# A change to a kernel

A Trainium2 kernel in raw Bass. Each change is traced through the code before it is run; then its result is given, and at the end why.

## The inputs

The reference program's inputs, by name, type and shape:

~~~text
x: float32 [8, 256, 128, 128]
L0_conv_offset_w: float32 [8, 256, 3, 3]
L0_conv_offset_b: float32 [8]
L0_conv_mod_w: float32 [4, 256, 3, 3]
L0_conv_mod_b: float32 [4]
L0_conv_kv_w: float32 [512, 256, 1, 1]
L0_conv_kv_b: float32 [512]
L0_conv_out_w: float32 [256, 256, 1, 1]
L0_conv_out_b: float32 [256]
L1_conv_weight: float32 [256, 1]
L1_conv_bias: float32 [256, 1]
~~~

## The kernel

This version passes the check below. Parts that the changes do not touch are left out, as marked.

~~~python
from contextlib import ExitStack
import concourse.bass as bass
from concourse import mybir
ALU = mybir.AluOpType
ACT = mybir.ActivationFunctionType
AX_X = mybir.AxisListType.X
F32 = mybir.dt.float32
U32 = mybir.dt.uint32
P = 128
C, H, W = 256, 128, 128
PIX = H * W
CC = C // P
G = 4
CG = C // G
NTAP = 9
NO = 3 * G
NT = NTAP * NO
NA = C + NT
ROWS = 4
BP = ROWS * W
BLOCKS = H // ROWS
PAIRS = BLOCKS // 2
# ... lines 23 to 31 stand in the diff
RING = 4
SHORT = 2
SAMP_FREE = 4
GRAM_FULL = 3
S0 = 4 * BP
YB = 2 * BP
NY = PIX // YB
GN1 = 8
GZ = 16
EPS_GN, EPS_Z = 1e-5, 1e-4
MAGIC = 12582912.0
def newton_factors():
    low, factors = (EPS_Z / (4 * GZ)) ** 0.5, []
    while low < 1 - 1e-9:
        f = min(2.6, 3 / (1 + low + low * low)) ** 0.5
        factors.append(f)
        low = min(f * r * (3 - (f * r) ** 2) / 2 for r in (low, 1.0))
    return factors
FACTORS = newton_factors()
def deform_zca_kernel(nc, B, x, wA, biasA, bias_off, wO, bias_o, w_z, bias_z, out):
    v2 = [nc.dram_tensor(f"v2_{j}", [IMG], F32, kind="Internal").ap() for j in range(2)]
    x1 = nc.dram_tensor("x1", [B, CC, P, PIX], F32, kind="Internal").ap()
    x_v = x.rearrange("b (c p) h w -> b p c (h w)", p=P)
# ... lines 55 to 61 stand in the diff
            return ctx.enter_context(nc.sbuf_tensor(name, shape, dt))
        def ps(name):
            return ctx.enter_context(nc.psum_tensor(name, [P, 512], F32))
        def sem(name):
            return ctx.enter_context(nc.semaphore(name))
        ident = sb("ident", [P, P])
        shift = sb("shift", [P, 3, P])
        avg8 = sb("avg8", [P, P])
        same16 = sb("same16", [P, P])
        wA_sb = sb("wA_sb", [P, CC, NA])
        wO_sb = sb("wO_sb", [P, CC, C])
        biasA_sb = sb("biasA_sb", [P, NA])
        off_b = sb("off_b", [P, NO])
        bo_sb = sb("bo_sb", [P, CC])
        wz_sb = sb("wz_sb", [P, CC])
        bz_sb = sb("bz_sb", [P, CC])
        grid = sb("grid", [P, H, 2 * G])
        first_patch = sb("first_patch", [P, QR, G])
        opening = sb("opening", [P, 4, CC])
        wB = sb("wB", [P, CC, NA])
        mean_bc = sb("mean_bc", [P, CC, P])
        biasB = sb("biasB", [P, NA])
        taps = sb("taps", [P, 2, QR + 2, NT])
        tsum = sb("tsum", [P, QR, 3 * NO])
# ... lines 86 to 92 stand in the diff
        sampT = sb("sampT", [P, CC, BP])
        xr_mem = [sb(f"xr_mem{m}", [P, CC, 2, BP]) for m in range(2)]
        x1T = sb("x1T", [P, ROWS, CC, P + 1])
        gram = sb("gram", [P, B, CC, P + 1])
        xs_mem = sb("xs_mem", [P, CC, 2, BP])
        bst = sb("bst", [P, CC, BLOCKS, 6])
        mv = sb("mv", [P, CC, 2])
        msq = sb("msq", [P, CC])
        mean_x = sb("mean_x", [P, CC])
        rstd_x = sb("rstd_x", [P, CC])
        pt = {n: sb("p_" + n, [P, QR, 2 * G]) for n in ("ix", "a", "b", "c", "m0", "m1")}
# ... lines 104 to 109 left out
        psI = ps("psI")
        psT = [ps(f"psT{i}") for i in range(2)]
        psO = [ps(f"psO{i}") for i in range(2)]
        psG = ps("psG")
        const_ld = sem("const_ld")
# ... lines 115 to 117 left out
        setup_v = sem("setup_v")
# ... lines 119 to 121 left out
        st0_used = [sem(f"st0_used{j}") for j in range(2)]
        st_v = sem("st_v")
        st_a = sem("st_a")
# ... lines 125 to 132 stand in the diff
        psI_free = sem("psI_free")
        off_full = sem("off_full")
        w_now = sem("w_now")
# ... lines 136 to 144 left out
        weighted = sem("weighted")
        sampled = [[sem(f"sampled{j}{h}") for h in range(2)] for j in range(2)]
        psT_full = [sem(f"psT_full{j}") for j in range(2)]
        psT_free = [sem(f"psT_free{j}") for j in range(2)]
        psO_full = [sem(f"psO_full{j}") for j in range(2)]
# ... lines 150 to 153 left out
        psG_free = sem("psG_free")
# ... lines 155 to 157 left out
        ns_t = sem("ns_t")
        ns_zy = sem("ns_zy")
        ns_zt = sem("ns_zt")
# ... lines 161 to 167 stand in the diff
        taps_all = taps[:, :, :, :].rearrange("p m r n -> p (m r n)")
        x1T_all = x1T[:, :, :, :].rearrange("p r c n -> p (r c n)")
        sampT_all = sampT[:, :, :].rearrange("p c n -> p (c n)")
        wB_all = wB[:, :, :].rearrange("p c n -> p (c n)")
        def area(base, at, n):
            return base[:, at:at + n]
# ... lines 174 to 204 left out
        def samples_turn(b, i, j):
            if isinstance(b, int) and isinstance(i, int) and b == i == j == 0:
                return 0
            return (b * PAIRS + i) * 4 + 2 * j - 1
        def x1_turn(b, i, j):
            end = isinstance(b, int) and isinstance(i, int) and (b, i, j) == (B - 1, PAIRS - 1, 1)
            return (b * PAIRS + i) * 4 + 2 * j + (1 if end else 2)
        def conv_of(a, s, i, m, q):
            return (s, 0, 0, 0) if ends(i)[1] else (a, i + 1, 1 - m, q + m)
        xs0 = [patch[j][:, :, :].rearrange("p j e -> p (j e)").rearrange("p (c n) -> p c n", c=CC)
               for j in range(2)]
        conv_bank = {False: (*psA, *psA), True: (*psA, *psO)}
# ... lines 217 to 222 stand in the diff
        sums = area(small, 32, CC * B).rearrange("p (c b) -> p c b", b=B)
        st2 = area(small, 48, CC * B * 2).rearrange("p (c b k) -> p c b k", b=B, k=2)
        g_b = area(small, 80, CC * B).rearrange("p (c b) -> p c b", b=B)
        a_b = area(small, 96, CC * B).rearrange("p (c b) -> p c b", b=B)
        d_b = area(small, 112, CC * B).rearrange("p (c b) -> p c b", b=B)
        mu = area(small, 128, CC)
        gmu = area(small, 136, CC * B).rearrange("p (c b) -> p c b", b=B)
        cst = area(small, 152, CC * B).rearrange("p (c b) -> p c b", b=B)
        tr = area(small, 168, CC)
        rtr = area(small, 172, CC)
        srt = area(small, 176, CC)
        var = area(small, 184, CC * B).rearrange("p (c b) -> p c b", b=B)
        scr = area(taps_all, 0, CC * B * P).rearrange("p (c b n) -> p c b n", b=B, n=P)
        cov = area(x1T_all, 0, CC * P).rearrange("p (c n) -> p c n", n=P)
        Y = area(x1T_all, 256, CC * P).rearrange("p (c n) -> p c n", n=P)
        Z = area(x1T_all, 512, CC * P).rearrange("p (c n) -> p c n", n=P)
        T = area(x1T_all, 768, CC * P).rearrange("p (c n) -> p c n", n=P)
        rowsT = area(sampT_all, 0, CC * 4 * P).rearrange("p (c k n) -> p c k n", k=4, n=P)
        dg = area(wB_all, 0, CC * P).rearrange("p (c n) -> p c n", n=P)
        pw = area(wB_all, 256, CC * P).rearrange("p (c n) -> p c n", n=P)
        amap = area(small, 256, CC * P).rearrange("p (c n) -> p c n", n=P)
# ... lines 244 to 250 stand in the diff
                  .rearrange("p (c n) -> p c n", c=CC) for p_n in patch for k in range(2)]
        y_bank = ((*psO, *psA), (*psT, psI, psG))
# ... lines 253 to 261 left out
        def _(eng):
            for dst, src in ((wA_sb[:, :, :], wA.rearrange("(c p) n -> p c n", p=P)),
                             (wO_sb[:, :, :], wO.rearrange("(c p) n -> p c n", p=P)),
                             (biasA_sb[:, :], biasA.partition_broadcast(P)),
# ... lines 266 to 271 stand in the diff
                return x_v[bass.ds(b, 1), :, :, bass.ds(eng.snap(i * (2 * BP)), 2 * BP)]\
                    .rearrange("a p c n -> (a p) c n")
# ... lines 274 to 279 left out
            def load_a(b, i, m):
                src = pixels(b, i)
                if not (isinstance(b, int) and isinstance(i, int) and b == 0 and i == 0):
                    eng.wait_ge(row_full[1][ROWS - 1], b * PAIRS + i)
# ... lines 284 to 292 left out
            def image(p, g, a, s):
# ... lines 294 to 302 left out
                def pair(i, m, q):
                    first, last = ends(i)
                    ca, ci, cm, cq = conv_of(a, s, i, m, q)
# ... lines 306 to 321 left out
            for j in range(NY):
                eng.dma_start(y_buf[j], x1_v[0, :, :, j * YB:(j + 1) * YB]).then_inc(y_ld[j], 16)
            with eng.Fori(1, B) as b:
                for j in range(NY):
                    eng.wait_ge(y_st[j], b * 16)
                    alone(eng)
                    eng.dma_start(y_buf[j], x1_v[bass.ds(b, 1), :, :, j * YB:(j + 1) * YB]
                                  .rearrange("a p c n -> (a p) c n")).then_inc(y_ld[j], 16)
            for j in range(NY):
                eng.wait_ge(y_st[j], B * 16)
        @block.vector
        def _(eng):
# ... lines 334 to 350 stand in the diff
                    ins = eng.bn_stats(bst[:, c, bass.ds(i * 2 + j, 1), :]
                                       .rearrange("p a s -> p (a s)"), xs[j][:, c, :])
                if j == 1:
                    ins.then_inc(st_used, 1)
            NS = 7
            def prep(b):
                count = 0
                def step(ins):
                    nonlocal count
                    count += 1
                    ins.then_inc(st_v, 1)
                    eng.wait_ge(st_v, b * NS + count)
# ... lines 363 to 379 left out
                eng.tensor_tensor(rstd_x[:, :], pg[:, :, 1], msq[:, :], ALU.subtract)\
                   .then_inc(psI_free, 1)
                eng.wait_ge(psI_free, b * 2 + 2)
# ... lines 383 to 386 left out
                for c in range(CC):
                    eng.tensor_scalar(wB[:, c, :], wA_sb[:, c, :], rstd_x[:, c:c + 1],
                                      None, ALU.mult).then_inc(w_ready, 1)
# ... lines 390 to 392 left out
                eng.tensor_tensor(biasB[:, :], biasA_sb[:, :], psI[:, 0:NA], ALU.subtract)\
                   .then_inc(psI_free, 1)
                eng.wait_ge(psI_free, b * 2 + 3)
            def conv_out(b, i, m, q, j, rows, wide, shared=False):
                top = ends(i)[0]
                for r in rows:
                    k, row = r % 2, j * ROWS + r
# ... lines 400 to 412 stand in the diff
                    elif row == 0:
                        eng.tensor_tensor(taps[:, 1 - m, QR + 1, :], bank[:, C:NA], biasB[:, C:NA],
                                          ALU.add)
                    elif row == QR - 1:
                        eng.tensor_tensor(taps[:, 1 - m, 0, :], bank[:, C:NA], biasB[:, C:NA],
                                          ALU.add)
                    ins = eng.tensor_tensor(taps[:, m, row + 1, :], bank[:, C:NA], biasB[:, C:NA],
                                            ALU.add)
                    if not (shared and row == QR - 1):
                        ins.then_inc(psA_free[k], 1)
            def sum_taps(b, q, m, more):
                bottom = ends(q)[1] and not more
                for k in range(2):
                    eng.wait_ge(psA_free[k], (b * PAIRS + q) * 4 + (5 if bottom else 7))
                if bottom:
                    eng.wait_ge(edge, 1)
                eng.tensor_tensor(tsum[:, :, :], taps[:, m, 0:QR, 0:3 * NO],
                                  taps[:, m, 1:QR + 1, 3 * NO:6 * NO], ALU.add).then_inc(summed, 1)
                eng.wait_ge(summed, (b * NQ + q) * 2 + 1)
                eng.tensor_tensor(tsum[:, :, :], tsum[:, :, :], taps[:, m, 2:QR + 2, 6 * NO:NT],
                                  ALU.add).then_inc(summed, 1)
            NV = 19
            def place(b, q, wide):
                ix, a, bb, cc, m0, m1 = (pt[n][:, :, :] for n in ("ix", "a", "b", "c", "m0", "m1"))
                tm, th, w0, w1, ia = (pm[n][:, :, :] for n in ("tm", "th", "w0", "w1", "ia"))
                pq = off_now[wide]
                base = (b * NQ + q) * NV
                count = 0
                def step(ins):
                    nonlocal count
                    count += 1
                    ins.then_inc(place_v, 1)
                    return base + count
                eng.wait_ge(off_full, b * NQ + q + 1)
                eng.tensor_tensor(tm, pq[:, :, 2 * G:NO],
                                  off_b[:, 2 * G:NO].unsqueeze(1).to_broadcast([P, QR, G]),
                                  ALU.add).then_inc(mod_in, 1)
                moved = step(eng.tensor_tensor(a, pq[:, :, 0:2 * G], grid[:, bass.ds(q * QR, QR), :],
                                               ALU.add))
                eng.wait_ge(place_v, moved)
                eng.sem_inc(psA_free[1], 1)
                position = step(eng.tensor_scalar(ix, a, W / (W - 1.0), 0.5, ALU.mult,
                                                  ALU.subtract))
                eng.wait_ge(place_v, position)
                low = step(eng.tensor_scalar(a, ix, 0.5, 0.0, ALU.subtract, ALU.max))
                eng.wait_ge(place_v, low)
                high = step(eng.tensor_scalar(a, a, W - 2.0, MAGIC, ALU.min, ALU.add))
                eng.wait_ge(place_v, high)
# ... lines 461 to 467 stand in the diff
                right1 = step(eng.tensor_scalar(cc, ix, -1.0, 2.0, ALU.mult, ALU.add))
# ... lines 469 to 475 stand in the diff
                hats = step(eng.tensor_tensor(m1, ix, cc, ALU.min))
                eng.wait_ge(mod_out, b * NQ + q + 1)
                factor = step(eng.tensor_scalar(th, th, 1.0, None, ALU.add))
                eng.wait_ge(place_v, hats)
                eng.wait_ge(place_v, factor)
                step(eng.scalar_tensor_tensor(w0, m0[:, :, G:2 * G], 0.0, th, ALU.max, ALU.mult))
                rows = step(eng.scalar_tensor_tensor(w1, m1[:, :, G:2 * G], 0.0, th, ALU.max,
                                                     ALU.mult))
# ... lines 484 to 490 stand in the diff
                assert count == NV
                eng.sem_inc(placed, 1)
            def weights_in(i):
                eng.tensor_copy(weight_now, weight[:, bass.ds(i * (2 * NJ * 4), 2 * NJ * 4)])\
                   .then_inc(w_now, 1)
            def sample(b, i, m, q, j, h):
                n = 2 * m + j
                half = (b * PAIRS + i) * 4 + 2 * j + h + 1
# ... lines 499 to 508 left out
                eng.wait_ge(weighted, half)
# ... lines 510 to 514 left out
                eng.wait_ge(halved, half)
                if h == 0 and not (isinstance(b, int) and isinstance(i, int) and b == i == 0):
                    eng.wait_ge(psT_free[CC - 1], samples_turn(b, i - 1, j) + SAMP_FREE + 1)
# ... lines 518 to 520 left out
            def residual(b, i, m, q, j):
                eng.wait_ge(xr_ld[m], (b * (PAIRS // 2) + q) * 16 + 16)
                for o in range(CC):
                    eng.wait_ge(psO_full[o], (b * PAIRS + i) * 2 + j + 2)
# ... lines 525 to 527 left out
            def gram_add(b, i):
                eng.wait_ge(psG_full[1], b * PAIRS + i + 1 + GRAM_FULL)
                eng.wait_ge(psG_free, b * PAIRS + i + 1)
                gb = gram[:, bass.ds(b, 1), :, :].rearrange("p a c n -> p (a c n)")
                eng.tensor_tensor(gb, gb, psG[:, 0:CC * (P + 1)], ALU.add).then_inc(psG_free, 1)
            def image(p, g, a, s):
                if a is None and g is None:
                    with eng.Fori(0, PIX // S0 // 2) as i:
                        for j in range(2):
                            eng.wait_ge(st0_ld[j], i * 16 + 16)
                            for c in range(CC):
                                for n in range(S0 // BP):
                                    at = (i * 2 + j) * (S0 // BP) + n
                                    ins = eng.bn_stats(bst[:, c, bass.ds(at, 1), :]
                                                       .rearrange("p a s -> p (a s)"),
                                                       xs0[j][:, c, n * BP:(n + 1) * BP])
                            ins.then_inc(st0_used[j], 1)
                    return
                def pair(i, m, q):
                    first, last = ends(i)
                    ca, ci, cm, cq = conv_of(a, s, i, m, q)
                    prepare = last and ca is not None
                    if last and a is not None and s is None:
                        eng.memset(taps[:, m, QR + 1, :], 0.0).then_inc(edge, 1)
# ... lines 552 to 597 left out
            def step(ins):
                nonlocal done
                done += 1
                ins.then_inc(wh_v, 1)
                eng.wait_ge(wh_v, done)
            eng.wait_ge(psG_free, B * PAIRS + 1)
# ... lines 604 to 669 left out
            for n, f in enumerate(FACTORS):
                for c in range(CC):
                    eng.wait_ge(ns_zy, n * CC + c + 1)
                    eng.scalar_tensor_tensor(T[:, c, :], psA[c][:, 0:P], -0.5 * f * f, i15, ALU.mult,
                                             ALU.add).then_inc(ns_t, 1)
                for c in range(CC):
                    eng.wait_ge(ns_zt, n * CC + c + 1)
                    eng.tensor_scalar(Y[:, c, :], psT[c][:, 0:P], f, None, ALU.mult)
                    ins = eng.tensor_scalar(Z[:, c, :], psO[c][:, 0:P], f, None, ALU.mult)
                ins.then_inc(ns_new, 1)
# ... lines 680 to 690 left out
            for c in range(CC):
                eng.wait_ge(wh_p, P_CST + CC - 1)
                step(eng.tensor_scalar(cst[:, c, :], psG[:, c * B:(c + 1) * B], -1.0,
                                       bz_sb[:, c:c + 1], ALU.mult, ALU.add))
            with eng.Fori(0, B) as b:
                for j in range(NY):
                    eng.wait_ge(y_add[j], b + 1)
                for c in range(CC):
                    eng.tensor_scalar(amap[:, c, :], pw[:, c, :], rs[:, c, bass.ds(b, 1)], None,
                                      ALU.mult).then_inc(map_v, 1)
                    eng.tensor_copy(cnow[:, c:c + 1], cst[:, c, bass.ds(b, 1)]).then_inc(map_v, 1)
# ... lines 702 to 708 stand in the diff
                        ins = eng.scalar_tensor_tensor(part, y_bank[j % 2][k][:, :],
                                                       cnow[:, c:c + 1], part, ALU.add, ALU.add)
                    ins.then_inc(y_add[j], 1)
# ... lines 712 to 718 stand in the diff
            for free in psT_free:
                eng.sem_inc(free, SAMP_FREE)
# ... lines 721 to 723 left out
            eng.memset(shift[:, :, :], 0.0).then_inc(zeros, 1)
# ... lines 725 to 727 left out
            eng.affine_select(out=ident[:, :], in_=ident[:, :], compare_op=ALU.not_equal, fill=1.0,
                              base=0, pattern=[[-1, P]], channel_multiplier=1).then_inc(consts, 1)
            for d in range(3):
                eng.affine_select(out=shift[:, d, :], in_=shift[:, d, :], compare_op=ALU.not_equal,
                                  fill=1.0, base=1 - d, pattern=[[-1, P]],
                                  channel_multiplier=1).then_inc(consts, 1)
            done = 4
            for m, g in ((avg8, GN1), (same16, GZ)):
                eng.affine_select(out=m[:, :], in_=m[:, :], compare_op=ALU.is_ge, fill=0.0, base=0,
                                  pattern=[[-g, P // g], [0, g]],
                                  channel_multiplier=1).then_inc(consts, 1)
                done += 1
                eng.wait_ge(consts, done)
                eng.affine_select(out=m[:, :], in_=m[:, :], compare_op=ALU.is_ge, fill=0.0,
                                  base=g - 1, pattern=[[g, P // g], [0, g]],
                                  channel_multiplier=-1).then_inc(consts, 1)
                done += 1
            eng.iota(grid[:, :, 0:G], pattern=[[0, H], [0, G]], base=0, channel_multiplier=1,
# ... lines 746 to 752 stand in the diff
                eng.wait_ge(sampled[j][1], b * PAIRS + i + 1)
                eng.wait_ge(index_cp, (b * PAIRS + i) * 2 + j + 1)
                alone(eng)
                for t in range(NJ):
# ... lines 757 to 759 left out
                    eng.indirect_dma_start(
                        out=patch[n][:, t, :], out_offset=None, in_=v2_flat[k],
                        in_offset=bass.IndirectOffsetOnAxis(ap=index_now[n][:, t:t + 1], axis=1),
# ... lines 763 to 773 left out
        def whiten_tensor(eng):
# ... lines 775 to 801 left out
            eng.matmul(psI[:, 0:CC], same16[:, :], tr, start=True, stop=True).then_inc(wh_p, 1)
            for n in range(len(FACTORS)):
# ... lines 804 to 807 left out
                for c in range(CC):
                    eng.wait_ge(ns_t, n * CC + c + 1)
                    eng.matmul(psT[c][:, 0:P], Y[:, c, :], T[:, c, :], start=True, stop=True)
# ... lines 811 to 817 left out
            for c in range(CC):
                eng.matmul(psG[:, c * B:(c + 1) * B], pw[:, c, :], gmu[:, c, :],
                           start=True, stop=True).then_inc(wh_p, 1)
# ... lines 821 to 827 stand in the diff
                eng.matmul(psI[:, 0:CC * 2], avg8[:, :], mv[:, :, :].rearrange("p c k -> p (c k)"),
                           start=True, stop=True).then_inc(psI_full, 1)
                eng.wait_ge(w_ready, (b + 1) * 4)
                eng.wait_ge(psI_free, b * 2 + 2)
                for c in range(CC):
                    mm = eng.matmul(psI[:, 0:NA], mean_bc[:, c, :], wB[:, c, :],
                                    start=(c == 0), stop=(c == CC - 1))
                mm.then_inc(psI_full, 1)
            def conv_rows(b, i, m, q, j, rows, wide):
                if j == 0 and 0 in rows:
                    eng.wait_ge(xa_ld[m], (b * (PAIRS // 2) + q) * 16 + 16)
                for r in rows:
                    k = r % 2
                    free = (b * PAIRS + i) * 4 + 2 * j + r // 2 + (0 if wide else 1)
                    if not (isinstance(free, int) and free == 0):
                        eng.wait_ge(psA_free[k], free)
                    for c in range(CC):
# ... lines 845 to 850 stand in the diff
                    eng.wait_ge(psA_free[1], (b * PAIRS + q) * 4 + 8)
                for dx in range(3):
                    mm = eng.matmul(off_now[wide], shift[:, dx, :], tsum[:, :, dx * NO:(dx + 1) * NO],
                                    start=(dx == 0), stop=(dx == 2))
                mm.then_inc(off_full, 1)
            def turn_samples(b, i, m, q, j):
                for h in range(2):
                    eng.wait_ge(sampled[j][h], b * PAIRS + i + 3)
                for c in range(CC):
                    eng.wait_ge(psT_free[c], samples_turn(b, i, j) + SAMP_FREE)
                    for r in range(ROWS):
                        mm = eng.transpose(psT[c][:, r * W:(r + 1) * W],
                                           samp[j][:, r, c * P:(c + 1) * P], ident[:, :])
                    mm.then_inc(psT_full[c], 1)
            def out_conv(b, i, m, q, j):
                for h in range(CC):
                    eng.wait_ge(psT_free[h], samples_turn(b, i, j) + SAMP_FREE + 1)
                for o in range(CC):
                    eng.wait_ge(psO_free[o], (b * PAIRS + i) * 2 + j + 1)
                    for h in range(CC):
                        mm = eng.matmul(psO[o][:, :], wO_sb[:, h, o * P:(o + 1) * P],
                                        sampT[:, h, :], start=(h == 0), stop=(h == CC - 1))
                    mm.then_inc(psO_full[o], 1)
            def turn_x1(b, i, m, q, j):
                for o in range(CC):
                    eng.wait_ge(psO_free[o], (b * PAIRS + i) * 2 + j + 2)
                for h in range(2):
                    eng.wait_ge(psT_free[h], x1_turn(b, i, j) + SAMP_FREE)
                    for r in range(2):
                        for c in range(CC):
                            at = (r * CC + c) * P
                            row = 2 * h + r
                            mm = eng.transpose(psT[h][:, at:at + P],
                                               xr[m][j][:, c, row * W:(row + 1) * W], ident[:, :])
                    mm.then_inc(psT_full[h], 1)
            def gram_block(b, i, m, q, j):
                opens, closes = j == 0, j == 1
                for h in range(2):
                    eng.wait_ge(psT_free[h], x1_turn(b, i, j) + SAMP_FREE + 1)
                if opens:
                    eng.wait_ge(psG_free, b * PAIRS + i + 1)
                for c in range(CC):
                    for r in range(ROWS):
                        mm = eng.matmul(psG[:, c * (P + 1):(c + 1) * (P + 1)], x1T[:, r, c, 0:P],
                                        x1T[:, r, c, :], start=(opens and c == 0 and r == 0),
                                        stop=(closes and c == CC - 1 and r == ROWS - 1))
                mm.then_inc(psG_full[j], 1)
            def image(p, g, a, s):
                if a is None and g is None:
                    return
                def pair(i, m, q):
                    first, last = ends(i)
                    ca, ci, cm, cq = conv_of(a, s, i, m, q)
                    prepare = last and ca is not None
                    for j in range(2):
                        def conv(rows):
# ... lines 907 to 942 stand in the diff
                    turn_x1(g, PAIRS - 2, 0, PAIRS // 2 - 1, 1)
                    out_conv(g, *end, 0)
# ... lines 945 to 948 left out
                    gram_block(g, *end, 0)
                    turn_x1(g, *end, 1)
# ... lines 951 to 958 stand in the diff
                eng.wait_ge(map_v, (b + 1) * (2 * CC))
                alone(eng)
                for j in range(NY):
                    eng.wait_ge(y_ld[j], b * 16 + 16)
                    if j < 2:
                        eng.wait_ge(y_add[j + NY - 2], b + 1)
                    else:
                        eng.wait_ge(y_add[j - 2], b + 2)
                    for k in range(CC * YB // 512):
# ... lines 968 to 993 stand in the diff
                for h in range(CC):
                    eng.wait_ge(psT_full[h], samples_turn(b, i, j) + 1)
                    eng.activation(sampT[:, h, :], psT[h][:, :], ACT.Copy).then_inc(psT_free[h], 1)
            def x1_store(b, i, m):
                at = eng.snap(i * (2 * BP))
                bb = eng.snap(b) if not isinstance(b, int) else b
                for o in range(CC):
                    eng.wait_ge(psO_free[o], (b * PAIRS + i) * 2 + 3)
                eng.dma_start(x1_v[bass.ds(bb, 1), :, :, bass.ds(at, 2 * BP)]
# ... lines 1003 to 1005 left out
            def x1_out(b, i, m, q, j):
                eng.wait_ge(psG_full[1 - j], b * PAIRS + i + j + GRAM_FULL)
                for h in range(2):
                    eng.wait_ge(psT_full[h], x1_turn(b, i, j) + 1)
                    eng.activation(x1T[:, 2 * h:2 * h + 2, :, 0:P].rearrange("p r c n -> p (r c) n"),
                                   psT[h][:, :].rearrange("p (q n) -> p q n", n=P), ACT.Copy)\
                       .then_inc(psT_free[h], 1)
# ... lines 1013 to 1018 left out
            def modulation(b, q):
                eng.wait_ge(mod_in, b * NQ + q + 1)
                eng.activation(pm["th"][:, :, :], pm["tm"][:, :, :], ACT.Tanh).then_inc(mod_out, 1)
            def image(p, g, a, s, k):
                def pair(i, m, q):
                    first, last = ends(i)
                    ca, ci, cm, cq = conv_of(a, s, i, m, q)
                    prepare = last and ca is not None
                    for j in range(2):
                        if not last:
                            if g is not None:
# ... lines 1030 to 1055 stand in the diff
                    x1_out(g, PAIRS - 2, 0, PAIRS // 2 - 1, 1)
                    x1_store(g, PAIRS - 2, 0)
                    samples_out(g, *end, 1)
                    x1_out(g, *end, 0)
# ... lines 1060 to 1069 stand in the diff
            with eng.Fori(1, B // 2 - 1) as h:
                for k in range(2):
                    image(h * 2 + k - 1, h * 2 + k, h * 2 + k + 1, h * 2 + k + 2, 1 - k)
# ... lines 1073 to 1078 left out
            with eng.Fori(0, B) as b:
                for j in range(NY):
                    eng.wait_ge(y_add[j], b + 2)
# ... lines 1082 to 1115 left out
~~~

## The check

Each version is built for the chip and then run in the instruction-level simulator with its race detector on. The run must end, and the outputs must be finite and agree with the reference within bounds. A version can fail by a data race, a semaphore race, a deadlock, NaN or inf, wrong values, a read of memory that it has not written, or a refusal by the build. The simulator fills memory that was never written with NaN and refuses most reads of bytes that still belong to an earlier tile.

## Change 1, to the kernel above

~~~diff
--- before.py
+++ after.py
@@ -23,9 +23,9 @@
 NJ = ROWS * G
 PATCH = 4 * CG
 ENT = 2 * CG
-VROWS = H
-VROW = G * W * ENT
-IMG = VROWS * VROW
+VCOL = G * H * ENT
+VPITCH = VCOL + 2 * PATCH
+IMG = W * VPITCH
 QR = 2 * ROWS
 NQ = H // QR
 NH = NJ // 2
@@ -55,7 +55,9 @@
     out_v = out.rearrange("b (c p) h w -> b p c (h w)", p=P)
     x1_v = x1.rearrange("b c p n -> b p c n")
     v2_flat = [v.rearrange("(a n) -> a n", a=1) for v in v2]
-    v2_rows = [v.rearrange("(r x e) -> x r e", x=W, e=ENT) for v in v2]
+    v2_cols = [v.rearrange("(x n) -> x n", x=W)[:, 0:VCOL].rearrange("x (g r e) -> x g r e", g=G, e=ENT)
+               for v in v2]
+    v2_gaps = [v.rearrange("(x n) -> x n", x=W)[:, VCOL:VPITCH] for v in v2]
     ctx = ExitStack()
     with ctx:
         def sb(name, shape, dt=F32):
@@ -86,7 +88,7 @@
         index = sb("index", [P, H * G], U32)
         weight = sb("weight", [P, H * G * 4])
         xa_mem = [sb(f"xa_mem{m}", [P, CC, 2, BP]) for m in range(2)]
-        vring = [sb(f"vring{m}", [P, QR + 1, G, 2, CG]) for m in range(2)]
+        vring = [sb(f"vring{m}", [P, G, QR, 2, CG]) for m in range(2)]
         index_now = [sb(f"index_now{n}", [P, NJ], U32) for n in range(RING)]
         patch = [sb(f"patch{n}", [P, NJ, PATCH]) for n in range(RING)]
         samp_mem = sb("samp_mem", [P, 2, ROWS, C])
@@ -125,8 +127,9 @@
         xa_ld = [sem(f"xa_ld{m}") for m in range(2)]
         row_full = [[sem(f"row_full{j}{r}") for r in range(ROWS)] for j in range(2)]
         psA_free = [sem(f"psA_free{j}") for j in range(2)]
-        v_row = sem("v_row")
-        v_dup = sem("v_dup")
+        v_rows = [[sem(f"v_rows{j}{h}") for h in range(2)] for j in range(2)]
+        shifted = [[sem(f"shifted{j}{h}") for h in range(2)] for j in range(2)]
+        v_next = [[sem(f"v_next{j}{h}") for h in range(2)] for j in range(2)]
         v_st = [sem(f"v_st{m}") for m in range(2)]
         w_ready = sem("w_ready")
         psI_full = sem("psI_full")
@@ -161,7 +164,7 @@
         ns_new = sem("ns_new")
         map_v = sem("map_v")
         y_ld = [sem(f"y_ld{j}") for j in range(NY)]
-        y_mm = [sem(f"y_mm{j}") for j in range(NY)]
+        y_mm = sem("y_mm")
         y_add = [sem(f"y_add{j}") for j in range(NY)]
         y_st = [sem(f"y_st{j}") for j in range(NY)]
         small = samp_mem[:, :, :, :].rearrange("p j r n -> p (j r n)")
@@ -217,6 +220,12 @@
         off_now = {wide: conv_bank[wide][ROWS - 1][:, NA:NA + QR * NO]
                    .rearrange("p (r o) -> p r o", o=NO) for wide in (False, True)}
         weight_now = psI[:, 512 - 2 * NJ * 4:512]
+        v_now = [bank[:, :].rearrange("p (g r e) -> p g r e", g=G, e=CG) for bank in psT]
+        def v_half(m, j, h, k):
+            low = j * ROWS + 2 * h
+            return vring[m][:, :, low:low + 2, k, :]
+        def before(b, i, m, q, j):
+            return (b, i, m, q, 0) if j == 1 else (b, i - 1, 1 - m, q - 1 + m, 1)
         block = ctx.enter_context(nc.Block())
         gm = area(small, 0, CC * B).rearrange("p (c b) -> p c b", b=B)
         rs = area(small, 16, CC * B).rearrange("p (c b) -> p c b", b=B)
@@ -244,7 +253,7 @@
         i15 = area(wB_all, 512, P)
         cnow = area(small, 512, CC)
         y_buf = [mem[:, :, :, :].rearrange("p c j n -> p c (j n)") for mem in (*xa_mem, xs_mem)]
-        y_buf += [v[:, half * ROWS:(half + 1) * ROWS, :, :, :].rearrange("p r g k e -> p (r g k e)")
+        y_buf += [area(v[:, :, :, :, :].rearrange("p g r k e -> p (g r k e)"), half * CC * YB, CC * YB)
                   .rearrange("p (c n) -> p c n", c=CC) for v in vring for half in range(2)]
         y_buf += [weight[:, :].rearrange("p (c n) -> p c n", c=CC)]
         y_buf += [area(p_n[:, :, :].rearrange("p j e -> p (j e)"), k * CC * YB, CC * YB)
@@ -266,6 +275,8 @@
                              (off_b[:, :], bias_off.partition_broadcast(P)),
                              (bo_sb[:, :], bias_o), (wz_sb[:, :], w_z), (bz_sb[:, :], bias_z)):
                 eng.dma_start(dst, src).then_inc(const_ld, 16)
+            for gap in v2_gaps:
+                eng.dma_start(gap, x_v[0, :, 0, 0:VPITCH - VCOL]).then_inc(const_ld, 16)
             for n, store in enumerate((*v_st, *x1_st)):
                 eng.dma_start(opening[:, n, :], bias_o).then_inc(store, 16)
             def pixels(b, i):
@@ -334,17 +345,15 @@
             eng.memset(taps[:, 0, 0, :], 0.0).then_inc(setup_v, 1)
             eng.memset(x1T[:, :, :, :], 1.0).then_inc(setup_v, 1)
             eng.memset(gram[:, :, :, :], 0.0).then_inc(setup_v, 1)
-            eng.memset(vring[0][:, QR, :, 0, :], 0.0).then_inc(setup_v, 1)
-            eng.memset(vring[1][:, QR, :, 0, :], 0.0).then_inc(setup_v, 1)
             eng.wait_ge(consts, 11)
-            eng.wait_ge(const_ld, 16 * 7)
-            eng.wait_ge(setup_v, 5)
+            eng.wait_ge(const_ld, 16 * 9)
+            eng.wait_ge(setup_v, 3)
             eng.tensor_tensor(grid[:, :, :], grid[:, :, :],
                               off_b[:, 0:2 * G].unsqueeze(1).to_broadcast([P, H, 2 * G]), ALU.add)\
                .then_inc(setup_v, 1)
-            eng.tensor_scalar(first_patch[:, :, :], first_patch[:, :, :], float(W * ENT), None, ALU.mult)\
+            eng.tensor_scalar(first_patch[:, :, :], first_patch[:, :, :], float(H * ENT), None, ALU.mult)\
                .then_inc(setup_v, 1)
-            eng.wait_ge(setup_v, 7)
+            eng.wait_ge(setup_v, 5)
             def take_stats(b, i, j):
                 eng.wait_ge(st_ld, ((b - 1) * PAIRS + i) * 16 + 16)
                 for c in range(CC):
@@ -400,13 +409,12 @@
                     eng.wait_ge(row_full[j][r], b * PAIRS + i + 2)
                     if row == 0:
                         eng.wait_ge(v_st[m], (b * (PAIRS // 2) + q) * 16 + 16)
-                    if row == QR - 1:
-                        eng.wait_ge(v_dup, (b * PAIRS + i) * 5 + 2)
-                    dst = vring[m][:, row + 1, :, 0, :]
+                    dst = vring[m][:, :, row, 0, :]
                     bank = conv_bank[wide][r]
-                    eng.tensor_tensor(dst, bank[:, 0:C].rearrange("p (g e) -> p g e", g=G),
-                                      biasB[:, 0:C].rearrange("p (g e) -> p g e", g=G), ALU.add)\
-                       .then_inc(v_row, 1)
+                    ins = eng.tensor_tensor(dst, bank[:, 0:C].rearrange("p (g e) -> p g e", g=G),
+                                            biasB[:, 0:C].rearrange("p (g e) -> p g e", g=G), ALU.add)
+                    if k == 1:
+                        ins.then_inc(v_rows[j][r // 2], 1)
                     if row == 0 and top:
                         eng.memset(taps[:, 1 - m, QR + 1, :], 0.0)
                         eng.memset(taps[:, m, 0, :], 0.0)
@@ -461,7 +469,7 @@
                 corner = step(eng.tensor_scalar(a, a, MAGIC, None, ALU.subtract))
                 eng.wait_ge(place_v, corner)
                 distance = step(eng.tensor_tensor(ix, ix, a, ALU.subtract))
-                column = step(eng.scalar_tensor_tensor(ia, a[:, :, 0:G], float(ENT),
+                column = step(eng.scalar_tensor_tensor(ia, a[:, :, 0:G], float(VPITCH),
                                                        first_patch[:, :, :], ALU.mult, ALU.add))
                 eng.wait_ge(place_v, distance)
                 right = step(eng.tensor_scalar(bb, ix, -1.0, 1.0, ALU.mult, ALU.add))
@@ -469,7 +477,7 @@
                 eng.wait_ge(place_v, column)
                 step(eng.scalar_tensor_tensor(
                     index[:, bass.ds(q * (QR * G), QR * G)].rearrange("p (r g) -> p r g", g=G),
-                    a[:, :, G:2 * G], float(VROW), ia, ALU.mult, ALU.add))
+                    a[:, :, G:2 * G], float(ENT), ia, ALU.mult, ALU.add))
                 eng.wait_ge(place_v, right)
                 step(eng.scalar_tensor_tensor(m0, ix, 1.0, bb, ALU.add, ALU.min))
                 eng.wait_ge(place_v, right1)
@@ -484,7 +492,7 @@
                 eng.wait_ge(place_v, rows)
                 wv = weight[:, bass.ds(q * (QR * G * 4), QR * G * 4)]\
                     .rearrange("p (r g k) -> p r g k", g=G, k=4)
-                for k, (mx, wy) in enumerate(((m0, w0), (m0, w1), (m1, w0), (m1, w1))):
+                for k, (mx, wy) in enumerate(((m0, w0), (m1, w0), (m0, w1), (m1, w1))):
                     stored = step(eng.scalar_tensor_tensor(wv[:, :, :, k], mx[:, :, 0:G], 0.0, wy,
                                                            ALU.max, ALU.mult))
                 eng.wait_ge(place_v, stored)
@@ -702,7 +710,7 @@
                 eng.wait_ge(map_v, (b + 1) * (2 * CC))
                 alone(eng)
                 for j in range(NY):
-                    eng.wait_ge(y_mm[j], b + 1)
+                    eng.wait_ge(y_mm, b * NY + j + 1)
                     for k in range(CC * YB // 512):
                         c, at = k // (YB // 512), k % (YB // 512) * 512
                         part = y_buf[j][:, c, at:at + 512]
@@ -712,7 +720,7 @@
         @block.gpsimd
         def _(eng):
             for free in (st_used, *st0_used, *row_full[0], *row_full[1], *psO_free,
-                         *psO_full, psG_free, *psA_free, psI_free, v_dup, *y_add):
+                         *psO_full, psG_free, *psA_free, psI_free, *y_add):
                 eng.sem_inc(free, 1)
             for free in (*sampled[0], *sampled[1]):
                 eng.sem_inc(free, 2)
@@ -746,7 +754,7 @@
                      allow_small_or_imprecise_dtypes=True).then_inc(consts, 1)
             eng.iota(grid[:, :, G:2 * G], pattern=[[1, H], [0, G]], base=0, channel_multiplier=0,
                      allow_small_or_imprecise_dtypes=True).then_inc(consts, 1)
-            eng.iota(first_patch[:, :, :], pattern=[[0, QR], [1, G]], base=G, channel_multiplier=0,
+            eng.iota(first_patch[:, :, :], pattern=[[0, QR], [1, G]], base=0, channel_multiplier=0,
                      allow_small_or_imprecise_dtypes=True).then_inc(consts, 1)
             def gather(b, k, i, m, j):
                 n = 2 * m + j
@@ -821,7 +829,7 @@
         @block.tensor
         def _(eng):
             eng.wait_ge(consts, 11)
-            eng.wait_ge(const_ld, 16 * 7)
+            eng.wait_ge(const_ld, 16 * 9)
             def prep(b):
                 eng.wait_ge(st_v, b * 7 + 3)
                 eng.wait_ge(psI_free, b * 2 + 1)
@@ -845,6 +853,16 @@
                         mm = eng.matmul(conv_bank[wide][r][:, 0:NA], xa[m][j][:, c, r * W:(r + 1) * W],
                                         wB[:, c, :], start=(c == 0), stop=(c == CC - 1))
                     mm.then_inc(row_full[j][r], 1)
+            def next_column_free(b, i, m, q, j, h):
+                eng.wait_ge(v_next[j][h], b * PAIRS + i + 1)
+            def samples_free(b, i, m, q, j, h):
+                eng.wait_ge(psT_free[h], samples_turn(b, i, j) + SAMP_FREE + 1)
+            def x1_free(b, i, m, q, j, h):
+                eng.wait_ge(psT_free[h], x1_turn(b, i, j) + SAMP_FREE + 1)
+            def next_column(b, i, m, q, j, h):
+                eng.wait_ge(v_rows[j][h], b * PAIRS + i + 1)
+                eng.matmul(v_now[h], shift[:, 2, :], v_half(m, j, h, 0), start=True, stop=True)\
+                   .then_inc(shifted[j][h], 1)
             def offsets(b, q, more, wide):
                 eng.wait_ge(summed, (b * NQ + q) * 2 + 2)
                 if not wide and not (ends(q)[1] and not more):
@@ -907,36 +925,71 @@
                             if ca is not None:
                                 conv_rows(ca, ci, cm, cq, j, rows, g is None)
                         one, two, three = (ago(k, p, g, i, m, q, j) for k in (1, 2, 3))
+                        here = (ca, ci, cm, cq, j)
+                        last_conv = before(a, i + 1, 1 - m, q + m, 0) if j == 0 else (ca, ci, cm, cq, 0)
                         if g is None:
                             if prepare and j == 0:
+                                next_column_free(*before(*last_conv), 1)
+                                next_column(*last_conv, 1)
                                 prep(ca)
-                            if j == 0:
                                 conv(range(ROWS))
                             else:
-                                conv((0, 1, 2))
-                                offsets(a, i, s is not None, g is None)
+                                conv((0, 1))
+                                next_column_free(*before(*last_conv), 1)
+                                next_column(*last_conv, 1)
+                                conv((2,))
+                                if j == 1:
+                                    offsets(a, i, s is not None, g is None)
                                 conv((3,))
+                            next_column_free(*last_conv, 0)
+                            next_column(*here, 0)
+                            if prepare and j == 1:
+                                next_column_free(*last_conv, 1)
+                                next_column(*here, 1)
                         else:
                             alongside = not (prepare and j == 0)
+                            turned = a is not None if j == 0 else ca is not None
                             if alongside:
                                 conv((0, 1))
                             if three is not None:
+                                if turned:
+                                    next_column_free(*last_conv, 1)
+                                    if prepare and j == 1:
+                                        next_column_free(*last_conv, 0)
                                 turn_x1(*three)
                             if two is not None:
                                 out_conv(*two)
                             if alongside:
                                 conv((2,))
+                            if alongside and ca is not None:
+                                if three is not None:
+                                    x1_free(*three, 0)
+                                else:
+                                    next_column_free(*last_conv, 0)
+                                next_column(*here, 0)
                             if a is not None and j == 1:
                                 offsets(a, i, s is not None, g is None)
                             if alongside:
                                 conv((3,))
                             if one is not None:
+                                if three is None:
+                                    next_column_free(*last_conv, 1)
+                                if alongside and ca is not None:
+                                    next_column_free(*here, 0)
                                 turn_samples(*one)
                             if three is not None:
                                 gram_block(*three)
                             if not alongside:
                                 prep(ca)
                                 conv(range(ROWS))
+                                samples_free(*one, 0)
+                                next_column(*here, 0)
+                            if ca is not None:
+                                if one is not None:
+                                    samples_free(*one, 1)
+                                else:
+                                    next_column_free(*last_conv, 1)
+                                next_column(*here, 1)
                 pairs(eng, pair)
                 if a is None and s is None:
                     end = PAIRS - 1, 1, PAIRS // 2 - 1
@@ -951,8 +1004,13 @@
                     gram_block(g, *end, 1)
             def first_conv():
                 prep(0)
-                for j in range(2):
-                    conv_rows(0, 0, 0, 0, j, range(ROWS), True)
+                conv_rows(0, 0, 0, 0, 0, range(ROWS), True)
+                next_column(0, 0, 0, 0, 0, 0)
+                conv_rows(0, 0, 0, 0, 1, (0, 1), True)
+                next_column(0, 0, 0, 0, 0, 1)
+                conv_rows(0, 0, 0, 0, 1, (2, 3), True)
+                next_column_free(0, 0, 0, 0, 0, 0)
+                next_column(0, 0, 0, 0, 1, 0)
             run(eng, image, first_conv)
             whiten_tensor(eng)
             with eng.Fori(0, B) as b:
@@ -968,26 +1026,20 @@
                         c, at = k // (YB // 512), k % (YB // 512) * 512
                         mm = eng.matmul(y_bank[j % 2][k][:, :], amap[:, c, :],
                                         y_buf[j][:, c, at:at + 512], start=True, stop=True)
-                    mm.then_inc(y_mm[j], 1)
+                    mm.then_inc(y_mm, 1)
         @block.scalar
         def _(eng):
             def root(b):
                 eng.wait_ge(st_v, b * 7 + 6)
                 eng.activation(rstd_x[:, :], rstd_x[:, :], ACT.Sqrt).then_inc(st_a, 1)
-            def dup(b, i, m, j, rows):
-                low = j * ROWS + rows[0]
-                eng.wait_ge(v_row, (b * PAIRS + i) * QR + low + len(rows))
-                if low == 0:
-                    eng.activation(vring[m][:, 0, :, 0, :], vring[1 - m][:, QR, :, 0, :], ACT.Copy)\
-                       .then_inc(v_dup, 1)
-                eng.activation(vring[m][:, low:low + len(rows), :, 1, :],
-                               vring[m][:, low + 1:low + len(rows) + 1, :, 0, :], ACT.Copy)\
-                   .then_inc(v_dup, 1)
+            def column_out(b, i, m, j, h):
+                eng.wait_ge(shifted[j][h], b * PAIRS + i + 1)
+                eng.activation(v_half(m, j, h, 1), v_now[h], ACT.Copy).then_inc(v_next[j][h], 1)
             def v_store(b, k, i, m):
-                row = eng.snap(i * (2 * NJ))
-                eng.wait_ge(v_dup, (b * PAIRS + i) * 5 + 6)
-                eng.dma_start(v2_rows[k][:, bass.ds(row, 2 * NJ), :],
-                              vring[m][:, 0:QR, :, :, :].rearrange("p r g k e -> p (r g) (k e)"))\
+                row = eng.snap(i * QR)
+                eng.wait_ge(v_next[1][1], b * PAIRS + i + 1)
+                eng.dma_start(v2_cols[k][:, :, bass.ds(row, QR), :],
+                              vring[m][:, :, :, :, :].rearrange("p g r k e -> p g r (k e)"))\
                    .then_inc(v_st[m], 16)
             def samples_out(b, i, m, q, j):
                 eng.wait_ge(psO_full[CC - 1], (b * PAIRS + i) * 2 + j + 1)
@@ -1030,26 +1082,45 @@
                                 indices(g, i + 1, 1 - m, j)
                         elif a is not None:
                             indices(a, 0, 0, j)
-                        if ca is not None and not (prepare and j == 0):
-                            dup(ca, ci, cm, j, (0, 1))
                         one, three = ago(1, p, g, i, m, q, j), ago(3, p, g, i, m, q, j)
                         if three is not None:
                             x1_out(*three)
                             if j == 0:
                                 x1_store(*three[:3])
-                        if prepare and j == 0:
+                        if g is None:
+                            if not (prepare and j == 1):
+                                pb, pi, pm_, pq_, pj = before(a, i + 1, 1 - m, q + m, j)
+                                column_out(pb, pi, pm_, pj, 1)
+                                if j == 0:
+                                    v_store(pb, k, pi, pm_)
+                            else:
+                                column_out(ca, ci, cm, 0, 1)
+                            if prepare and j == 0:
+                                root(ca)
+                            if a is not None and j == 1:
+                                modulation(a, i)
+                            column_out(ca, ci, cm, j, 0)
+                            if prepare and j == 1:
+                                column_out(ca, ci, cm, 1, 1)
+                                v_store(ca, 1 - k, ci, cm)
+                        elif ca is not None:
+                            if not (prepare and j == 0):
+                                column_out(ca, ci, cm, j, 0)
+                            if j == 1:
+                                modulation(a, i)
                             if one is not None:
                                 samples_out(*one)
-                            root(ca)
-                            dup(ca, ci, cm, j, (0, 1))
-                        if ca is not None:
-                            dup(ca, ci, cm, j, (2, 3))
+                            if prepare and j == 0:
+                                root(ca)
+                                column_out(ca, ci, cm, j, 0)
+                            column_out(ca, ci, cm, j, 1)
                             if j == 1:
                                 v_store(ca, 1 - k if last else k, ci, cm)
-                        if a is not None and j == 1:
-                            modulation(a, i)
-                        if one is not None and not (prepare and j == 0):
-                            samples_out(*one)
+                        else:
+                            if a is not None and j == 1:
+                                modulation(a, i)
+                            if one is not None:
+                                samples_out(*one)
                 pairs(eng, pair)
                 if a is None and s is None:
                     end = PAIRS - 1, 1, PAIRS // 2 - 1
@@ -1060,10 +1131,8 @@
                     x1_out(g, *end, 1)
                     x1_store(g, PAIRS - 1, 1)
             root(0)
-            for j in range(2):
-                for rows in ((0, 1), (2, 3)):
-                    dup(0, 0, 0, j, rows)
-            v_store(0, 0, 0, 0)
+            for j, h in ((0, 0), (0, 1), (1, 0)):
+                column_out(0, 0, 0, j, h)
             image(None, None, 0, 1, 0)
             image(None, 0, 1, 2, 1)
             image(0, 1, 2, 3, 0)
~~~

### Trace

1. Hunks in order.
- Constants: `VCOL` = 65536, `VPITCH` = 66048, `IMG` = 8454144.
- Views `v2_cols` [x, g, r, e] and `v2_gaps`.
- `vring` becomes [P, G, QR, 2, CG].
- `v_rows`, `shifted`, `v_next` (four each) replace `v_row`, `v_dup`.
- `y_mm` becomes one semaphore.
- `v_now` aliases `psT`; helpers `v_half`, `before`.
- `y_buf` views of `vring` recut.
- Two gap DMAs on `const_ld`.
- Vector setup: two memsets gone, counts 9, 3, 5, scale `H * ENT`.
- `conv_out`: new `dst`, `v_dup` wait gone, increment on odd rows.
- `place`: factors `VPITCH`, `ENT`, weight order.
- Vector `y_mm` wait; GpSimd presets; iota base 0.
- Tensor: `const_ld` count, `next_column` and its waits, `first_conv`, `y_mm` increment.
- Scalar: `column_out` replaces `dup`; `v_store` and the order change.

2. Setup counts. 7 + 2 DMAs give 144 = `16 * 9` on both waiting engines. Three memsets give 3, two more steps give 5. Each gap is [128, 512], as is `x_v[0, :, 0, 0:512]`. Gathers depend on `index`, which VectorE writes after its `const_ld` wait, so the gap fill has landed first.

3. Does the index match the layout? It is x·66048 + g·16384 + y·128. The largest, x = y = 126 and g = 3, is below 2^24 and so exact in fp32. Its 256 elements end at 49152 + 16128 + 256 = 65536, the end of `VCOL`. A patch holds (y,x), (y,x+1), (y+1,x), (y+1,x+1), which is `(m0, w0), (m1, w0), (m0, w1), (m1, w1)`. Slot `row` now holds image row `row`, hence base 0. The end of the gather's call and much of the body of `sample` are left out.

4. Shift direction. For d = 2 the fill stands where p − col − 1 = 0, so `lhsT.T @ rhs` gives out[col] = v[col+1], and zero at column 127. The k = 1 halves are fully written and finite.

5. Operands. `v_half` is [P, 4, 2, 64], an SBUF read of 512 elements. The output is 512 fp32, exactly the one bank that the Trainium skill ("PSUM — Partial Sum Buffer") allows a matmul. ScalarE reads PSUM and writes SBUF. Partitions come from dim 0 only, with three free dims behind it. `vring` has 4096 elements, two `y_buf` halves of 2048. SBUF shrinks, and semaphores fall by 5.

6. Completion order. `v_rows[j][r // 2]` rides on the odd row, and `v_store` waits on `v_next[1][1]` alone. Are the earlier writes covered? The same page calls the ScalarE and VectorE queues strict FIFO and says that an engine-attached increment fires on completion. The even row precedes the odd row, and `column_out(.., 1, 1)` is the last of its four. The merged `y_mm` is met at `b * NY + j + 1` by one increment only, since that page has matmuls complete in program order.

7. `vring[m]` reuse. Row 0 waits `v_st[m]`; for image 1, pair 0 the value is 144, the opening DMA plus eight stores. That store followed `v_next`, which followed `shifted`, so the matmul reads are over. The k = 1 writes come behind `v_rows`. The removed `v_dup` wait guarded slot `QR`, which is gone.

8. Image with `g is None`. `first_conv` turns (j,h) = (0,0), (0,1), then (1,0) after `v_next[0][0]` ≥ 1; ScalarE copies the same three.
- Pair 0, j = 0: `last_conv` = (0,0,0,0,1). TensorE waits `v_next[0][1]` ≥ 1 and turns (1,1) of pair 0, then waits `v_next[1][0]` ≥ 1 and turns (0,0) of pair 1. ScalarE copies (1,1), stores, copies (0,0).
- j = 1: waits `v_next[1][1]` ≥ 1 and `v_next[0][0]` ≥ 2. `modulation` lies between the two copies and needs `offsets`, which TensorE issues before the second turn.
- Pair 15, j = 0: waits 16 and 16; `root` precedes the copy that depends on `prep`. At j = 1 `before` gives (1, −1), value 16, then two waits of 17, then the store to `1 - k`.
Every write to `psT[h]` follows the copy of the previous one, and each semaphore gains one per pair.

9. Steady state. Bank 0 sees `turn_x1`, `x1_free(*three, 0)`, the turn, `next_column_free(*here, 0)`, `turn_samples`. Bank 1 sees `samples_free(*one, 1)`, the turn, and in the next step `next_column_free(*last_conv, 1)` ahead of `turn_x1`. At `prepare and j == 0` the bank 0 turn follows `samples_free(*one, 0)`, and j = 1 adds the h = 0 wait before `turn_x1`. ScalarE's order `x1_out`, copy h0, `modulation`, `samples_out`, copy h1 mirrors this, with `root` ahead of both copies in the prepare step.

10. First sampling image. Pair 0, j = 0 has neither `one` nor `three` and waits 17 on `v_next[1][0]` and `v_next[1][1]`. At j = 1 both copies are awaited before `turn_samples`. Pair 1, j = 0 has `three` None, yet `psT[0]` held the samples of block 0: can the turn overwrite them during `samples_out`? `out_conv(*two)` runs earlier in the step and waits `psT_free[h]` ≥ 0 + 4 + 1 for both banks. That line orders it.

11. End. With `s` None, pair 15 has `ca` None. At j = 0 `turned` holds and the last copy of `psT[1]` is awaited; at j = 1, and with `a` None, no new wait is issued, so none names a count that never comes.

12. Cycles through VectorE. Its pair order is left out. The h0 turn needs rows 0 and 1 drained ahead of `offsets`, and `offsets` itself waits `psA_free[1]` ≥ 4q + 8, which row 1 of j = 1 supplies, so no new demand arises at j = 1. The h1 turn needs row 3, whose matmul TensorE has issued earlier in the step. No printed wait closes a cycle.

13. Weighing. No certain fault appears; indices, weights, counts and bank hand-overs agree on first, middle and last trips. What remains rests on unprinted lines: VectorE's order and the gather's waits for the later first-image stores. The riskiest new access is the turn into `psT[0]` at pair 1, j = 0 of the first sampling image, closed by the `psT_free` wait in `out_conv`. The version is expected to pass.

Verdict before the run: it passes the check (chance of passing: 75 in 100).

### Result

The version passed the check. It also gave the right result on a Trainium2 chip.

## Why change 1 passed

A near version failed with a data race:

~~~text
PsumBankConflict: PSUM bank conflict (core 0): PE WRITE(psG) and the earlier DVE READ(psG) both use PSUM bank 7, partitions 0-31, and nothing orders them: the earlier instruction is DVE instruction #943 and engine PE is only synchronized with DVE instructions through #939.
Prior Instruction I-1864 : DVE TensorTensor out=[dt.float32@patch3_set+3584:[[4096, 128], [1, 512]]] in=[dt.float32@patch3_set+3584:[[4096, 128], [1, 512]], dt.float32@psG_set+504:[[512, 128], [1, 8], [0, 64]]] op=AluOpType.mult  update:S[weighted]++1
[cut]
~~~

From that version to this one (the hunks that bear on the fault; 9 others are left out):

~~~diff
--- before.py
+++ after.py
@@ -219,6 +220,6 @@
         off_now = {wide: conv_bank[wide][ROWS - 1][:, NA:NA + QR * NO]
                    .rearrange("p (r o) -> p r o", o=NO) for wide in (False, True)}
-        weight_now = psG[:, 512 - 2 * NJ * 4:512]
-        v_now = psI[:, :].rearrange("p (g r e) -> p g r e", g=G, e=CG)
+        weight_now = psI[:, 512 - 2 * NJ * 4:512]
+        v_now = [bank[:, :].rearrange("p (g r e) -> p g r e", g=G, e=CG) for bank in psT]
         def v_half(m, j, h, k):
             low = j * ROWS + 2 * h
@@ -853,12 +854,13 @@
                                         wB[:, c, :], start=(c == 0), stop=(c == CC - 1))
                     mm.then_inc(row_full[j][r], 1)
+            def next_column_free(b, i, m, q, j, h):
+                eng.wait_ge(v_next[j][h], b * PAIRS + i + 1)
+            def samples_free(b, i, m, q, j, h):
+                eng.wait_ge(psT_free[h], samples_turn(b, i, j) + SAMP_FREE + 1)
+            def x1_free(b, i, m, q, j, h):
+                eng.wait_ge(psT_free[h], x1_turn(b, i, j) + SAMP_FREE + 1)
             def next_column(b, i, m, q, j, h):
                 eng.wait_ge(v_rows[j][h], b * PAIRS + i + 1)
-                if not (isinstance(b, int) and isinstance(i, int) and b == i == j == h == 0):
-                    if (j, h) == (0, 0):
-                        eng.wait_ge(v_next[1][1], b * PAIRS + i)
-                    else:
-                        eng.wait_ge(v_next[j - 1 + h][1 - h], b * PAIRS + i + 1)
-                eng.matmul(v_now, shift[:, 2, :], v_half(m, j, h, 0), start=True, stop=True)\
+                eng.matmul(v_now[h], shift[:, 2, :], v_half(m, j, h, 0), start=True, stop=True)\
                    .then_inc(shifted[j][h], 1)
             def offsets(b, q, more, wide):
@@ -951,11 +962,19 @@
                             if alongside:
                                 conv((2,))
+                            if alongside and ca is not None:
+                                if three is not None:
+                                    x1_free(*three, 0)
+                                else:
+                                    next_column_free(*last_conv, 0)
+                                next_column(*here, 0)
                             if a is not None and j == 1:
                                 offsets(a, i, s is not None, g is None)
                             if alongside:
                                 conv((3,))
-                                if ca is not None:
-                                    next_column(ca, ci, cm, cq, j, 0)
                             if one is not None:
+                                if three is None:
+                                    next_column_free(*last_conv, 1)
+                                if alongside and ca is not None:
+                                    next_column_free(*here, 0)
                                 turn_samples(*one)
                             if three is not None:
~~~

The rule comes from the Trainium skill ("PSUM — Partial Sum Buffer"), and the message agrees with it: two engines may not use one bank × quadrant unordered, even on disjoint columns. The shift matmul needs 512 fp32, a whole bank, so the weak place is which bank it borrows.

The near version gave `v_now` all of `psI` and moved `weight_now` to `psG[:, 512 - 2 * NJ * 4:512]`, columns 384 to 511. The read that the message names, `psG_set+504`, lies there and increments `weighted`. The TensorE write is cut from the message. It is likely a `gram_block` matmul into columns 0 to 257, which waits on `psT_free` and `psG_free` but not on `weighted`.

This version leaves `weight_now` in `psI`. Inside the image loop the printed TensorE writes to `psI` are the matmuls of `prep`, behind `st_v` and `psI_free`, which VectorE increments; VectorE's `prep` is printed only in part, and no wait of VectorE on `psI_full` is among the printed lines. `v_now` borrows `psT`, whose other printed user in the image loop is ScalarE, and each hand-over has a wait. `x1_free(*three, 0)` precedes `next_column(*here, 0)`, and `next_column_free(*here, 0)` precedes `turn_samples`. At pair 1, j = 0 of the first sampling image `three` is None, and `out_conv` waits for `psT_free[h]` to reach `samples_turn(b, i, j) + SAMP_FREE + 1`, which keeps the turn behind `samples_out`.

The trace in hindsight. Steps 8 to 10 decided the forecast by following the hand-overs of `psT[0]` and `psT[1]`. The recounts agree: `VPITCH` 66048, `const_ld` 144, `v_st` 144, semaphores +12 −2 −15 = −5, waits of 16 and 17. Step 3 rested on the partly unprinted `sample`, step 10 on the unprinted `ago` and `pairs`, and step 12 on VectorE's unprinted pair order. The pass settles the doubts of step 13, a cycle through VectorE and the gather's waits for the later first-image stores, for the checked run. The trace did not examine `weight_now` in `psI`, the placement that the near version broke.

To carry over. When a change adds a matmul output to a PSUM bank already in use, or moves a view to another bank to make room, list every engine that touches that bank, on any columns. Then find the wait at each hand-over on first, steady and last trips.
